# Scheduling mode of the whole kernel and allocation of the hi/lo context tiles in the second attention pass

A Trainium2 kernel in Tile, reviewed for correctness before it was run.

## The reference

~~~python
import numpy as np
import jax
import jax.numpy as jnp
def _softmax(x, axis=-1):
    return jax.nn.softmax(x, axis=axis)
def _gelu(x):
    return jax.nn.gelu(x, approximate=True)
def _silu(x):
    return jax.nn.silu(x)
def _sigmoid(x):
    return jax.nn.sigmoid(x)
def _layernorm(x, axis=-1, eps=1e-05):
    m = jnp.mean(x, axis=axis, keepdims=True)
    v = jnp.var(x, axis=axis, keepdims=True)
    return (x - m) / jnp.sqrt(v + eps)
def _scatter_add(tgt, idx, src, axis=0):
    return tgt.at[idx].add(src)
def _segment_sum(src, seg, n):
    return jax.ops.segment_sum(src, seg, n)
kernel_name = 'mk_perceiver_d1_seqx_r4_b6d09a'
def setup_inputs(seed: int=0):
    np.random.seed(seed)
    _w = jnp.asarray
    def _rec_inputs():
        import jax
        import jax.numpy as jnp
        _rk = jax.random.key(seed)
        x = -0.0003929 + 0.9999 * jax.random.normal(jax.random.fold_in(_rk, 1), (1, 128, 512), jnp.float32)
        _lenS = 128 - jax.random.randint(jax.random.fold_in(_rk, 7), (1,), 0, max(1, 128 // 4) + 1, jnp.int32)
        _lenS2 = 12544 - jax.random.randint(jax.random.fold_in(_rk, 8), (1,), 0, max(1, 12544 // 4) + 1, jnp.int32)
        _ctx_2048P = jax.random.normal(jax.random.fold_in(_rk, 11), (1, 16, 512), jnp.float32)
        _ctx_2048c = jax.random.dirichlet(jax.random.fold_in(_rk, 511), 0.3 * jnp.ones((16,), jnp.float32), (1, 12544))
        _ctx_2048t = jnp.einsum('bsk,bkd->bsd', _ctx_2048c, _ctx_2048P)
        _ctx_2048t = _ctx_2048t * jax.lax.rsqrt(jnp.mean(jnp.square(_ctx_2048t)) + 1e-12) * 0.953939
        ctx_2048 = 2.81802e-05 + 1.00001 * (_ctx_2048t + 0.3 * jax.random.normal(jax.random.fold_in(_rk, 611), (1, 12544, 512), jnp.float32))
        return (x, ctx_2048)
    x, ctx_2048 = _rec_inputs()
    def _L0_xattn_setup():
        import jax, jax.numpy as jnp
        import numpy as np
        B, S, D = (8, 256, 512)
        H, HD = (16, 128)
        key = jax.random.key(seed)
        ks = jax.random.split(key, 6)
        fan_in = 1.0 / np.sqrt(D)
        return {'inputs_q': jax.random.normal(ks[0], (B, S, D), jnp.float32), 'inputs_kv': jax.random.normal(ks[1], (B, S, D), jnp.float32), 'Wq': jax.random.normal(ks[2], (D, H * HD), jnp.float32) * fan_in, 'Wk': jax.random.normal(ks[3], (D, H * HD), jnp.float32) * fan_in, 'Wv': jax.random.normal(ks[4], (D, H * HD), jnp.float32) * fan_in, 'Wo': jax.random.normal(ks[5], (H * HD, D), jnp.float32) * (1.0 / np.sqrt(H * HD))}
    _L0_xattn_all = _L0_xattn_setup()
    _L0_xattn_in = {k: v for k, v in _L0_xattn_all.items() if k in ('Wq', 'Wk', 'Wv', 'Wo')}
    del _L0_xattn_all
    def _L0_attn_setup():
        import jax, jax.numpy as jnp
        import numpy as np
        EPS = 1e-05
        CHUNK = 128
        def lightning_attn(q, k, v, ld, chunk=CHUNK):
            b, n, h, d = q.shape
            nc = n // chunk
            idx = jnp.arange(chunk)
            diff = idx[:, None] - idx[None, :]
            mask = diff >= 0
            D = jnp.exp(ld[:, None, None] * jnp.where(mask, diff, 0)) * mask
            q_decay = jnp.exp(ld[None, :] * (idx + 1)[:, None])
            k_decay = jnp.exp(ld[None, :] * (chunk - 1 - idx)[:, None])
            chunk_decay = jnp.exp(ld * chunk)
            qc = jnp.moveaxis(q.reshape(b, nc, chunk, h, d), 1, 0)
            kc = jnp.moveaxis(k.reshape(b, nc, chunk, h, d), 1, 0)
            vc = jnp.moveaxis(v.reshape(b, nc, chunk, h, d), 1, 0)
            def step(S, inp):
                qb, kb, vb = inp
                scores = jnp.einsum('bchd,bshd->bhcs', qb, kb) * D[None]
                o_intra = jnp.einsum('bhcs,bshd->bchd', scores, vb)
                o_inter = jnp.einsum('bchd,bhde->bche', qb, S) * q_decay[None, :, :, None]
                S_new = chunk_decay[None, :, None, None] * S + jnp.einsum('bshd,bshe->bhde', kb * k_decay[None, :, :, None], vb)
                return (S_new, o_intra + o_inter)
            S0 = jnp.zeros((b, h, d, d), dtype=q.dtype)
            S_final, oc = jax.lax.scan(step, S0, (qc, kc, vc))
            out = jnp.moveaxis(oc, 0, 1).reshape(b, n, h, d)
            return (out, S_final)
        def group_rmsnorm_fused_gate(o, gate, w, num_heads):
            b, n, d = o.shape
            hd = d // num_heads
            o = o * jax.nn.sigmoid(gate)
            og = o.reshape(b, n, num_heads, hd)
            og = og * jax.lax.rsqrt(jnp.mean(og * og, axis=-1, keepdims=True) + EPS)
            return og.reshape(b, n, d) * w
        key = jax.random.key(seed)
        ks = jax.random.split(key, 10)
        B, N, D, H = (2, 1024, 512, 16)
        HD = D // H
        s = 1.0 / np.sqrt(D)
        x = jax.random.normal(ks[0], (B, N, D), dtype=jnp.float32)
        log_decay = -jax.random.uniform(ks[1], (H,), dtype=jnp.float32, minval=0.01, maxval=1.0)
        Wq = jax.random.normal(ks[2], (D, D), dtype=jnp.float32) * s
        Wk = jax.random.normal(ks[3], (D, D), dtype=jnp.float32) * s
        Wv = jax.random.normal(ks[4], (D, D), dtype=jnp.float32) * s
        Wo = jax.random.normal(ks[5], (D, D), dtype=jnp.float32) * s
        Wg1 = jax.random.normal(ks[6], (D, HD), dtype=jnp.float32) * s
        Wg2 = jax.random.normal(ks[7], (HD, D), dtype=jnp.float32) / np.sqrt(HD)
        norm_w = jnp.ones((D,), dtype=jnp.float32)
        return {'x': x, 'log_decay': log_decay, 'Wq': Wq, 'Wk': Wk, 'Wv': Wv, 'Wo': Wo, 'Wg1': Wg1, 'Wg2': Wg2, 'norm_w': norm_w}
    _L0_attn_all = _L0_attn_setup()
    _L0_attn_in = {k: v for k, v in _L0_attn_all.items() if k in ('log_decay', 'Wq', 'Wk', 'Wv', 'Wo', 'Wg1', 'Wg2', 'norm_w')}
    del _L0_attn_all
    def _L0_ffn_setup():
        import jax, jax.numpy as jnp
        import numpy as np
        EPS = 1e-05
        def rms_norm(x):
            return x * jax.lax.rsqrt(jnp.mean(x * x, axis=-1, keepdims=True) + EPS)
        def act_quant(x):
            scale = 127.0 / jnp.clip(jnp.max(jnp.abs(x), axis=-1, keepdims=True), 1e-05)
            q = jnp.clip(jnp.round(x * scale), -128.0, 127.0) / scale
            return x + jax.lax.stop_gradient(q - x)
        def weight_quant(w):
            scale = 1.0 / jnp.clip(jnp.mean(jnp.abs(w)), 1e-05)
            q = jnp.clip(jnp.round(w * scale), -1.0, 1.0) / scale
            return w + jax.lax.stop_gradient(q - w)
        def bitlinear158(x, w, b):
            xq = act_quant(rms_norm(x))
            wq = weight_quant(w)
            return jnp.einsum('bsd,od->bso', xq, wq) + b
        def layer_norm(x, g, b):
            mu = jnp.mean(x, axis=-1, keepdims=True)
            var = jnp.mean((x - mu) ** 2, axis=-1, keepdims=True)
            return (x - mu) * jax.lax.rsqrt(var + EPS) * g + b
        key = jax.random.key(seed)
        ks = jax.random.split(key, 3)
        d, inner = (512, 2048)
        x = jax.random.normal(ks[0], (4, 512, d), dtype=jnp.float32)
        w1 = jax.random.normal(ks[1], (inner, d), dtype=jnp.float32) * 0.02
        b1 = jnp.zeros((inner,), jnp.float32)
        ln_g = jnp.ones((inner,), jnp.float32)
        ln_b = jnp.zeros((inner,), jnp.float32)
        w2 = jax.random.normal(ks[2], (d, inner), dtype=jnp.float32) * 0.02
        b2 = jnp.zeros((d,), jnp.float32)
        return {'x': x, 'w1': w1, 'b1': b1, 'ln_g': ln_g, 'ln_b': ln_b, 'w2': w2, 'b2': b2}
    _L0_ffn_all = _L0_ffn_setup()
    _L0_ffn_in = {k: v for k, v in _L0_ffn_all.items() if k in ('w1', 'b1', 'ln_g', 'ln_b', 'w2', 'b2')}
    del _L0_ffn_all
    return {'x': x, 'ctx_2048': ctx_2048, 'L0_xattn_Wq': _L0_xattn_in['Wq'], 'L0_xattn_Wk': _L0_xattn_in['Wk'], 'L0_xattn_Wv': _L0_xattn_in['Wv'], 'L0_xattn_Wo': _L0_xattn_in['Wo'], 'L0_attn_log_decay': _L0_attn_in['log_decay'], 'L0_attn_Wq': _L0_attn_in['Wq'], 'L0_attn_Wk': _L0_attn_in['Wk'], 'L0_attn_Wv': _L0_attn_in['Wv'], 'L0_attn_Wo': _L0_attn_in['Wo'], 'L0_attn_Wg1': _L0_attn_in['Wg1'], 'L0_attn_Wg2': _L0_attn_in['Wg2'], 'L0_attn_norm_w': _L0_attn_in['norm_w'], 'L0_ffn_w1': _L0_ffn_in['w1'], 'L0_ffn_b1': _L0_ffn_in['b1'], 'L0_ffn_ln_g': _L0_ffn_in['ln_g'], 'L0_ffn_ln_b': _L0_ffn_in['ln_b'], 'L0_ffn_w2': _L0_ffn_in['w2'], 'L0_ffn_b2': _L0_ffn_in['b2']}
def reference(x, ctx_2048, L0_xattn_Wq, L0_xattn_Wk, L0_xattn_Wv, L0_xattn_Wo, L0_attn_log_decay, L0_attn_Wq, L0_attn_Wk, L0_attn_Wv, L0_attn_Wo, L0_attn_Wg1, L0_attn_Wg2, L0_attn_norm_w, L0_ffn_w1, L0_ffn_b1, L0_ffn_ln_g, L0_ffn_ln_b, L0_ffn_w2, L0_ffn_b2):
    import jax
    import jax.numpy as jnp
    def _L0_xattn_ref(inputs_q, inputs_kv, Wq, Wk, Wv, Wo):
        import jax, jax.numpy as jnp
        import numpy as np
        B, S, D = (8, 256, 512)
        H, HD = (16, 128)
        b, sq, _ = inputs_q.shape
        skv = inputs_kv.shape[1]
        q = (inputs_q @ Wq).reshape(b, sq, H, HD) * (1.0 / np.sqrt(HD))
        k = (inputs_kv @ Wk).reshape(b, skv, H, HD)
        v = (inputs_kv @ Wv).reshape(b, skv, H, HD)
        scores = jnp.einsum('bqhd,bkhd->bhqk', q, k)
        attn = jax.nn.softmax(scores, axis=-1)
        ctx = jnp.einsum('bhqk,bkhd->bqhd', attn, v).reshape(b, sq, H * HD)
        return ctx @ Wo
    def _L0_attn_ref(x, log_decay, Wq, Wk, Wv, Wo, Wg1, Wg2, norm_w):
        import jax, jax.numpy as jnp
        import numpy as np
        EPS = 1e-05
        CHUNK = 128
        def lightning_attn(q, k, v, ld, chunk=CHUNK):
            b, n, h, d = q.shape
            nc = n // chunk
            idx = jnp.arange(chunk)
            diff = idx[:, None] - idx[None, :]
            mask = diff >= 0
            D = jnp.exp(ld[:, None, None] * jnp.where(mask, diff, 0)) * mask
            q_decay = jnp.exp(ld[None, :] * (idx + 1)[:, None])
            k_decay = jnp.exp(ld[None, :] * (chunk - 1 - idx)[:, None])
            chunk_decay = jnp.exp(ld * chunk)
            qc = jnp.moveaxis(q.reshape(b, nc, chunk, h, d), 1, 0)
            kc = jnp.moveaxis(k.reshape(b, nc, chunk, h, d), 1, 0)
            vc = jnp.moveaxis(v.reshape(b, nc, chunk, h, d), 1, 0)
            def step(S, inp):
                qb, kb, vb = inp
                scores = jnp.einsum('bchd,bshd->bhcs', qb, kb) * D[None]
                o_intra = jnp.einsum('bhcs,bshd->bchd', scores, vb)
                o_inter = jnp.einsum('bchd,bhde->bche', qb, S) * q_decay[None, :, :, None]
                S_new = chunk_decay[None, :, None, None] * S + jnp.einsum('bshd,bshe->bhde', kb * k_decay[None, :, :, None], vb)
                return (S_new, o_intra + o_inter)
            S0 = jnp.zeros((b, h, d, d), dtype=q.dtype)
            S_final, oc = jax.lax.scan(step, S0, (qc, kc, vc))
            out = jnp.moveaxis(oc, 0, 1).reshape(b, n, h, d)
            return (out, S_final)
        def group_rmsnorm_fused_gate(o, gate, w, num_heads):
            b, n, d = o.shape
            hd = d // num_heads
            o = o * jax.nn.sigmoid(gate)
            og = o.reshape(b, n, num_heads, hd)
            og = og * jax.lax.rsqrt(jnp.mean(og * og, axis=-1, keepdims=True) + EPS)
            return og.reshape(b, n, d) * w
        b, n, d = x.shape
        H = log_decay.shape[0]
        hd = d // H
        q = jax.nn.silu(jnp.einsum('bnd,de->bne', x, Wq).reshape(b, n, H, hd))
        k = jax.nn.silu(jnp.einsum('bnd,de->bne', x, Wk).reshape(b, n, H, hd))
        v = jax.nn.silu(jnp.einsum('bnd,de->bne', x, Wv).reshape(b, n, H, hd))
        o, _ = lightning_attn(q, k, v, log_decay)
        o = o.reshape(b, n, d)
        gate = jnp.einsum('bnk,kd->bnd', jnp.einsum('bnd,dk->bnk', x, Wg1), Wg2)
        o = group_rmsnorm_fused_gate(o, gate, norm_w, H)
        return jnp.einsum('bnd,de->bne', o, Wo)
    def _L0_ffn_ref(x, w1, b1, ln_g, ln_b, w2, b2):
        import jax, jax.numpy as jnp
        import numpy as np
        EPS = 1e-05
        def rms_norm(x):
            return x * jax.lax.rsqrt(jnp.mean(x * x, axis=-1, keepdims=True) + EPS)
        def act_quant(x):
            scale = 127.0 / jnp.clip(jnp.max(jnp.abs(x), axis=-1, keepdims=True), 1e-05)
            q = jnp.clip(jnp.round(x * scale), -128.0, 127.0) / scale
            return x + jax.lax.stop_gradient(q - x)
        def weight_quant(w):
            scale = 1.0 / jnp.clip(jnp.mean(jnp.abs(w)), 1e-05)
            q = jnp.clip(jnp.round(w * scale), -1.0, 1.0) / scale
            return w + jax.lax.stop_gradient(q - w)
        def bitlinear158(x, w, b):
            xq = act_quant(rms_norm(x))
            wq = weight_quant(w)
            return jnp.einsum('bsd,od->bso', xq, wq) + b
        def layer_norm(x, g, b):
            mu = jnp.mean(x, axis=-1, keepdims=True)
            var = jnp.mean((x - mu) ** 2, axis=-1, keepdims=True)
            return (x - mu) * jax.lax.rsqrt(var + EPS) * g + b
        h = jax.nn.silu(bitlinear158(x, w1, b1))
        h = jax.nn.gelu(h, approximate=False)
        h = layer_norm(h, ln_g, ln_b)
        return bitlinear158(h, w2, b2)
    x = x + _L0_xattn_ref(_layernorm(x, axis=-1), ctx_2048, L0_xattn_Wq, L0_xattn_Wk, L0_xattn_Wv, L0_xattn_Wo)
    x = x + _L0_attn_ref(_layernorm(x, axis=-1), L0_attn_log_decay, L0_attn_Wq, L0_attn_Wk, L0_attn_Wv, L0_attn_Wo, L0_attn_Wg1, L0_attn_Wg2, L0_attn_norm_w)
    x = x + _L0_ffn_ref(_layernorm(x, axis=-1), L0_ffn_w1, L0_ffn_b1, L0_ffn_ln_g, L0_ffn_ln_b, L0_ffn_w2, L0_ffn_b2)
    return x
_drawn_inputs = setup_inputs
def setup_inputs(seed=0):
    import zlib
    import numpy as np
    out = dict(_drawn_inputs(seed))
    spreads = {'L0_attn_norm_w': (1.0, 0.2),
     'L0_ffn_b1': (0.0, 0.1),
     'L0_ffn_ln_g': (1.0, 0.2),
     'L0_ffn_ln_b': (0.0, 0.1),
     'L0_ffn_b2': (0.0, 0.1)}
    factors = {}
    for name, (base, spread) in spreads.items():
        noise = np.random.default_rng([zlib.crc32(name.encode()), seed]).standard_normal(out[name].shape)
        drawn = base * np.exp(spread * noise) if base else spread * noise
        out[name] = jnp.asarray(drawn.astype(out[name].dtype))
    for name, factor in factors.items():
        out[name] = (out[name] * factor).astype(out[name].dtype)
    return out
~~~

## The kernel before

This version deadlocked:

~~~text
DeadlockException: Deadlock detected!
Tile wk_257 (needed by I-258, InstDMACopy from kernel.py::115) is waiting for a slot of tag 'wk' (without tag= or offset=, a tile's tag is its name) of pool 'pro' (bufs=3); all of that tag's slots are held by wk_214, wk_218, wk_222.
If the tiles on a line above must be live at the same time, raise bufs= for their tag or give some of them another tag.
  line 596, in kernel: with tile.TileContext(nc, linearize=True) as tc:
~~~

~~~python
from contextlib import ExitStack
import concourse.bass as bass
import concourse.tile as tile
from concourse import bass_isa, mybir
from concourse.masks import make_identity
from concourse._compat import with_exitstack
F32 = mybir.dt.float32
F32R = mybir.dt.float32r
BF16 = mybir.dt.bfloat16
I32 = mybir.dt.int32
AF = mybir.ActivationFunctionType
ALU = mybir.AluOpType
AX = mybir.AxisListType
P = 128
D = 512
NC = D // P
H = 16
HD = 128
LHD = D // H
G = 4
NG = H // G
S = 12544
NP = S // (2 * P)
FF = 2048
NF = FF // P
EPS = 1e-5
MAGIC = 12582912.0
@with_exitstack
def tile_perceiver_layer(
    ctx: ExitStack,
    tc: tile.TileContext,
    x: bass.AP,
    c: bass.AP,
    cT: bass.AP,
    x_wq: bass.AP,
    x_wkT: bass.AP,
    x_wv: bass.AP,
    x_wo: bass.AP,
    log_decay: bass.AP,
    a_wq: bass.AP,
    a_wk: bass.AP,
    a_wv: bass.AP,
    a_wo: bass.AP,
    a_wg1: bass.AP,
    a_wg2: bass.AP,
    a_norm_w: bass.AP,
    w1T: bass.AP,
    b1: bass.AP,
    ln_g: bass.AP,
    ln_b: bass.AP,
    w2T: bass.AP,
    b2: bass.AP,
    out: bass.AP,
):
    nc = tc.nc
    PSUM = bass.MemoryType.PSUM
    const = ctx.enter_context(tc.tile_pool(name="const", bufs=1))
    small = ctx.enter_context(tc.tile_pool(name="small", bufs=8))
    dram = ctx.enter_context(tc.tile_pool(name="dram", bufs=1, space=bass.MemoryType.DRAM))
    x0 = const.tile([P, D], F32, name="x0")
    nc.sync.dma_start(out=x0, in_=x)
    x1 = const.tile([P, D], F32, name="x1")
    ident = const.tile([P, P], F32, name="ident")
    make_identity(nc, ident)
    def col(name):
        return small.tile([P, 1], F32, tag="col_" + name, name=name)
    def row_rsqrt(src, mult=1.0):
        t = small.tile(list(src.shape), F32, tag="rsq", name="rsq")
        nc.vector.tensor_scalar(t, src, mult, EPS, ALU.mult, ALU.add)
        nc.scalar.activation(t, t, AF.Sqrt)
        r = small.tile(list(src.shape), F32, tag="rsr", name="rsr")
        nc.vector.reciprocal(r, t)
        return r
    def layernorm(dst, src, width):
        n = width // 512
        st = small.tile([P, n, 6], F32, tag="bn", name="bn")
        for i in range(n):
            nc.vector.bn_stats(out=st[:, i, :], in_=src[:, i * 512 : (i + 1) * 512])
        mv = small.tile([P, 2], F32, tag="mv", name="mv")
        nc.vector.bn_aggr(out=mv, in_=st)
        r = row_rsqrt(mv[:, 1:2])
        nc.vector.tensor_scalar(dst, src, mv[:, 0:1], r, ALU.subtract, ALU.mult)
    sc_d = [[dram.tile([P, 2, 1024], F32, name=f"sc{i}_{f}") for f in range(2)] for i in range(NP)]
    S1, S2, S3, S4, A11, A12, A22, A21 = range(8)
    B11, B21, B22, T1, T2, T3, T4 = range(7)
    att = ExitStack()
    ctp = att.enter_context(tc.tile_pool(name="ct", bufs=2))
    kqx = ExitStack()
    kqp = kqx.enter_context(tc.tile_pool(name="kq", bufs=1, side="right"))
    kqh = [[kqp.tile([P, 2, 512], F32R, name=f"kqh{f}_{s}") for s in range(7)] for f in range(2)]
    kql = [[kqp.tile([P, 2, 512], F32R, name=f"kql{f}_{s}") for s in range(7)] for f in range(2)]
    def load_ct(i):
        raw = ctp.tile([P, 8, 2, P], F32, tag="raw", name="ctr", bufs=1)
        nc.sync.dma_start(out=raw[:, A11:, :, :], in_=cT[i])
        return raw
    def split_ct(raw):
        r = lambda s: raw[:, s, :, :]
        nc.vector.tensor_tensor(r(S1), r(A21), r(A22), ALU.add)
        nc.vector.tensor_tensor(r(S3), r(A11), r(A21), ALU.subtract)
        nc.vector.tensor_tensor(r(S2), r(S1), r(A11), ALU.subtract)
        nc.vector.tensor_tensor(r(S4), r(A12), r(S2), ALU.subtract)
        hi = ctp.tile([P, 7, 2, P], F32R, tag="hi", name="cth")
        lo = ctp.tile([P, 7, 2, P], F32R, tag="lo", name="ctl")
        nc.scalar.copy(hi, raw[:, :7, :, :])
        nc.vector.tensor_tensor(lo, raw[:, :7, :, :], hi, ALU.subtract)
        return hi, lo
    with tc.tile_pool(name="pro", bufs=3) as pro, tc.tile_pool(name="pro1", bufs=1) as pro1, tc.tile_pool(
        name="ps_pro", bufs=2, space=PSUM
    ) as ps_pro:
        def load_w(h2):
            hs = slice(h2 * 256, (h2 + 1) * 256)
            wq = pro.tile([P, NC, 256], F32, tag="wq", name="wq")
            nc.sync.dma_start(out=wq, in_=x_wq[:, hs].rearrange("(c p) e -> p c e", p=P))
            wk = pro.tile([P, 2, D], F32, tag="wk", name="wk")
            nc.sync.dma_start(out=wk, in_=x_wkT[hs, :].rearrange("(h p) d -> p h d", p=P))
            return wq, wk
        ws = [load_w(h2) for h2 in range(3)]
        raw0 = load_ct(0)
        xn = pro.tile([P, D], F32, tag="qT", name="xn", bufs=2)
        layernorm(xn, x0, D)
        xnT = pro1.tile([P, NC, P], F32, name="xnT")
        pt = ps_pro.tile([P, NC, P], F32, tag="q", name="pt")
        for i in range(NC):
            nc.tensor.transpose(pt[:, i, :], xn[:, i * P : (i + 1) * P], ident)
        nc.vector.tensor_copy(xnT, pt)
        def project_q(wq):
            pq = ps_pro.tile([P, 2, P], F32, tag="q", name="pq")
            for j in range(2):
                for cc in range(NC):
                    nc.tensor.matmul(
                        pq[:, j, :],
                        lhsT=wq[:, cc, j * HD : (j + 1) * HD],
                        rhs=xnT[:, cc, :],
                        start=(cc == 0),
                        stop=(cc == NC - 1),
                    )
            qT = pro.tile([P, 2, P], F32, tag="qT", name="qT", bufs=2)
            nc.scalar.mul(qT, pq, HD**-0.5)
            return qT
        def project_k(h2, wk, qT, rawb):
            pk = ps_pro.tile([P, 2, 2, 256], F32, tag="k", name="pk")
            for cc in range(NC):
                for j in range(2):
                    nc.tensor.matmul(
                        pk[:, cc // 2, cc % 2, j * P : (j + 1) * P],
                        lhsT=wk[:, j, cc * P : (cc + 1) * P],
                        rhs=qT[:, j, :],
                        start=True,
                        stop=True,
                    )
            g, o = h2 // 2 % 2, h2 % 2 * 256
            nc.scalar.copy(rawb[:, :, g, :, o : o + 256], pk)
        def operands(f, rawb):
            b11, b12, b21, b22 = (rawb[:, a, b, :, :] for a in range(2) for b in range(2))
            def put(s, v):
                hi, lo = kqh[f][s], kql[f][s]
                nc.scalar.copy(hi, v)
                nc.vector.tensor_tensor(lo, v, hi, ALU.subtract)
            put(B11, b11)
            t1 = ctp.tile([P, 2, 512], F32, tag="hi", name="t1")
            nc.vector.tensor_tensor(t1, b12, b11, ALU.subtract)
            t2 = ctp.tile([P, 2, 512], F32, tag="lo", name="t2")
            nc.vector.tensor_tensor(t2, b22, t1, ALU.subtract)
            put(T2, t2)
            nc.vector.tensor_tensor(t2, b21, t2, ALU.subtract)
            put(T1, t1)
            nc.vector.tensor_tensor(t1, b22, b12, ALU.subtract)
            put(T3, t1)
            put(B21, b21)
            put(T4, t2)
            put(B22, b22)
        qT = project_q(ws[0][0])
        for h2 in range(8):
            if h2 + 3 < 8:
                ws.append(load_w(h2 + 3))
            nxt = project_q(ws[h2 + 1][0]) if h2 + 1 < 8 else None
            if h2 % 4 == 0:
                rawb = pro1.tile([P, 2, 2, 2, 512], F32, tag="rawb", name="rawb")
            project_k(h2, ws[h2][1], qT, rawb)
            qT = nxt
            if h2 % 4 == 3:
                operands(h2 // 4, rawb)
            if h2 == 3:
                cur = split_ct(raw0)
    mbp = att.enter_context(tc.tile_pool(name="mb", bufs=1))
    mb = [mbp.tile([P, 1024], F32, name=f"mb{f}") for f in range(2)]
    iop = att.enter_context(tc.tile_pool(name="io", bufs=3))
    p1 = ExitStack()
    mxp = p1.enter_context(tc.tile_pool(name="mx", bufs=1))
    mx = [mxp.tile([P, 1024], F32, name=f"mx{f}") for f in range(2)]
    tmp = p1.enter_context(tc.tile_pool(name="tmp", bufs=1))
    psx = ExitStack()
    ps_s = psx.enter_context(tc.tile_pool(name="ps_s", bufs=8, space=PSUM))
    def scores(i, f, hi, lo):
        def product(ps, a, b, first):
            n = 0
            for cc in range(2):
                for lt, rt in ((lo, kqh), (hi, kql), (hi, kqh)):
                    nc.tensor.matmul(
                        ps, lhsT=lt[:, a, cc, :], rhs=rt[f][b][:, cc, :], start=(first and n == 0), stop=(n == 5),
                        skip_group_check=True,
                    )
                    n += 1
            return ps
        def bank():
            return ps_s.tile([P, 512], F32, tag="s", name="ps")
        so = iop.tile([P, 2, 1024], F32, tag="io", name="so")
        c11, c12, c21, c22 = (so[:, j, b * 512 : (b + 1) * 512] for j in range(2) for b in range(2))
        p1s = tmp.tile([P, 512], F32, tag="p1", name="p1s")
        u2 = tmp.tile([P, 512], F32, tag="u2", name="u2")
        u3 = tmp.tile([P, 512], F32, tag="u3", name="u3")
        p1 = product(bank(), A11, B11, True)
        nc.scalar.copy(p1s, p1)
        p6 = product(bank(), S2, T2, True)
        nc.vector.tensor_tensor(u2, p6, p1s, ALU.add)
        p7 = product(bank(), S3, T3, True)
        nc.vector.tensor_tensor(u3, p7, u2, ALU.add)
        p5 = product(bank(), S1, T1, True)
        nc.vector.tensor_tensor(c22, p5, u3, ALU.add)
        p4 = product(bank(), A22, T4, True)
        nc.vector.tensor_tensor(c21, p4, u3, ALU.add)
        product(p1, A12, B21, False)
        nc.scalar.copy(c11, p1)
        product(p5, S4, B22, False)
        def finish():
            nc.vector.tensor_tensor(c12, p5, u2, ALU.add)
            if i == 0:
                nc.vector.tensor_tensor(mx[f], so[:, 0, :], so[:, 1, :], ALU.max)
            else:
                for j in range(2):
                    nc.vector.tensor_tensor(mx[f], mx[f], so[:, j, :], ALU.max)
            nc.sync.dma_start(out=sc_d[i][f], in_=so)
        return finish
    units = [(i, f) for i in range(NP - 2) for f in range(2)]
    units += [(i, f) for f in range(2) for i in (NP - 2, NP - 1)]
    cts = {0: cur}
    last = None
    for i, f in units:
        if i + 1 not in cts and i + 1 < NP:
            raw = load_ct(i + 1)
        last = scores(i, f, *cts[i])
        if (i, f) != units[-1]:
            last()
        if i + 1 not in cts and i + 1 < NP and (f == 1 or i == NP - 2):
            cts[i + 1] = split_ct(raw)
        if (i, f) == (NP - 1, 0):
            nc.gpsimd.partition_all_reduce(mb[0], mx[0], P, bass_isa.ReduceOp.max)
    kqx.close()
    prx = ExitStack()
    prp = prx.enter_context(tc.tile_pool(name="pr", bufs=2, side="right", reuse_waits="tile"))
    def load_pair(i, f):
        si = iop.tile([P, 2, 1024], F32, tag="io", name="si")
        nc.sync.dma_start(out=si, in_=sc_d[i][f])
        raw = ctp.tile([P, 2, D], F32, tag="raw", name="cr", bufs=1)
        nc.sync.dma_start(out=raw, in_=c[i])
        hi = ctp.tile([P, 2, D], F32R, tag="hi", name="ch")
        lo = ctp.tile([P, 2, D], F32R, tag="lo", name="cl")
        return si, hi, lo, raw
    def split_pair(si, hi, lo, raw):
        nc.scalar.copy(hi, raw)
        nc.vector.tensor_tensor(lo, raw, hi, ALU.subtract)
    def soften(si, j, f):
        s = si[:, j, :]
        nc.vector.tensor_tensor(s, s, mb[f], ALU.subtract)
        nc.scalar.activation(s, s, AF.Exp)
        ph = prp.tile([P, 1024], F32R, tag="ph", name="ph")
        nc.scalar.copy(ph, s)
        return s, ph
    def split(pr, ph):
        pl = prp.tile([P, 1024], F32R, tag="pl", name="pl")
        nc.vector.tensor_tensor(pl, pr, ph, ALU.subtract)
        return pl
    def weigh(pu, j, ch, cl, ph, pl, first, last):
        for b in range(2):
            for cc in range(NC):
                cs = slice(cc * P, (cc + 1) * P)
                bs = slice(b * 512, (b + 1) * 512)
                for n, (lt, rt) in enumerate(((cl, ph), (ch, pl), (ch, ph))):
                    nc.tensor.matmul(
                        pu[b][cc], lhsT=lt[:, j, cs], rhs=rt[:, bs], start=(first and n == 0), stop=(last and n == 2)
                    )
    steps = [(f, i, j) for f in range(2) for i in range(NP) for j in range(2)]
    pairs, soft = {}, {}
    def prefetch(k):
        if k < len(steps):
            f, i, j = steps[k]
            if j == 0:
                pairs[f, i] = load_pair(i, f)
    def start(k):
        if k < len(steps):
            f, i, j = steps[k]
            if j == 0:
                split_pair(*pairs[f, i])
            soft[k] = soften(pairs[f, i][0], j, f)
    prefetch(0)
    start(0)
    last()
    psx.close()
    nc.gpsimd.partition_all_reduce(mb[1], mx[1], P, bass_isa.ReduceOp.max)
    p1.close()
    keep = ExitStack()
    keepp = keep.enter_context(tc.tile_pool(name="keep", bufs=1))
    uT = [keepp.tile([P, NC, 1024], F32, name=f"uT{f}") for f in range(2)]
    lsum = [keepp.tile([P, 1024], F32, name=f"lsum{f}") for f in range(2)]
    rl = [keepp.tile([P, 1024], F32, name=f"rl{f}") for f in range(2)]
    with tc.tile_pool(name="ps_u", bufs=1, space=PSUM, reuse_waits="tile") as ps_u:
        prefetch(2)
        for k, (f, i, j) in enumerate(steps):
            first, last = i == 0 and j == 0, i == NP - 1 and j == 1
            pr, ph = soft.pop(k)
            pl = split(pr, ph)
            start(k + 1)
            prefetch(k + 3)
            if first:
                pu = [[ps_u.tile([P, 512], F32, name=f"pu{b}_{cc}") for cc in range(NC)] for b in range(2)]
                nc.vector.tensor_copy(lsum[f], pr)
            else:
                nc.vector.tensor_tensor(lsum[f], lsum[f], pr, ALU.add)
            weigh(pu, j, pairs[f, i][1], pairs[f, i][2], ph, pl, first, last)
            if last:
                for b in range(2):
                    for cc in range(NC):
                        dst = uT[f][:, cc, b * 512 : (b + 1) * 512]
                        if cc % 2 == 0:
                            nc.vector.tensor_copy(dst, pu[b][cc])
                        else:
                            nc.scalar.copy(dst, pu[b][cc])
                nc.gpsimd.partition_all_reduce(rl[f], lsum[f], P, bass_isa.ReduceOp.add)
            if i == 2 and j == 0 and f == 1:
                nc.vector.reciprocal(rl[0], rl[0])
    nc.vector.reciprocal(rl[1], rl[1])
    prx.close()
    wpool = ctx.enter_context(tc.tile_pool(name="w", bufs=4, side="right"))
    ps_s = ctx.enter_context(tc.tile_pool(name="ps_o", bufs=1, space=PSUM))
    ps_t = ctx.enter_context(tc.tile_pool(name="ps_t", bufs=2, space=PSUM))
    ps_v = ctx.enter_context(tc.tile_pool(name="ps_v", bufs=2, space=PSUM))
    ps_m = ctx.enter_context(tc.tile_pool(name="ps_m", bufs=2, space=PSUM))
    def by_cols(w, g):
        t = wpool.tile([P, NC, 512], F32, tag="w", name="w")
        nc.sync.dma_start(out=t, in_=w[:, g * 512 : (g + 1) * 512].rearrange("(c p) e -> p c e", p=P))
        return t
    def by_rows(w, g):
        t = wpool.tile([P, 4, D], F32, tag="w", name="w")
        nc.sync.dma_start(out=t, in_=w[g * 512 : (g + 1) * 512, :].rearrange("(h p) d -> p h d", p=P))
        return t
    def transpose_into(dst, src, n):
        for i0 in range(0, n, 4):
            k = min(4, n - i0)
            pt = ps_t.tile([P, 4, P], F32, tag="t", name="pt")
            for i in range(k):
                nc.tensor.transpose(pt[:, i, :], src[:, (i0 + i) * P : (i0 + i + 1) * P], ident)
            if (i0 // 4) % 2 == 0:
                nc.vector.tensor_copy(dst[:, i0 : i0 + k, :], pt[:, :k, :])
            else:
                nc.scalar.copy(dst[:, i0 : i0 + k, :], pt[:, :k, :])
    po = ps_s.tile([P, 2, 512], F32, tag="s", name="po")
    with tc.tile_pool(name="heads", bufs=2) as heads:
        cTs = {}
        def values(g):
            f, b = g // 2, g % 2
            wv = by_cols(x_wv, g)
            pc = ps_m.tile([P, G, P], F32, tag="m", name="pc")
            for j in range(G):
                for cc in range(NC):
                    nc.tensor.matmul(
                        pc[:, j, :],
                        lhsT=wv[:, cc, j * HD : (j + 1) * HD],
                        rhs=uT[f][:, cc, b * 512 + j * P : b * 512 + (j + 1) * P],
                        start=(cc == 0),
                        stop=(cc == NC - 1),
                    )
            cTs[g] = heads.tile([P, G, P], F32, tag="cT", name="cTg")
            nc.vector.tensor_tensor(
                cTs[g].rearrange("p a b -> p (a b)"), pc.rearrange("p a b -> p (a b)"),
                rl[f][:, b * 512 : (b + 1) * 512], ALU.mult,
            )
        def outs(g):
            wo = by_rows(x_wo, g)
            for j in range(G):
                h = g * G + j
                nc.tensor.matmul(po[:, 0, :], lhsT=cTs[g][:, j, :], rhs=wo[:, j, :], start=(h == 0), stop=(h == H - 1))
        for g in range(NG + 1):
            if g < NG:
                values(g)
            if g > 0:
                outs(g - 1)
    nc.vector.tensor_tensor(x1, po[:, 0, :], x0, ALU.add)
    keep.close()
    att.close()
    post = ctx.enter_context(tc.tile_pool(name="post", bufs=1))
    a_w = [by_rows(w, 0) for w in (a_wq, a_wk, a_wv, a_wo)]
    wg1 = post.tile([P, NC, P], F32, name="wg1")
    nc.gpsimd.memset(wg1, 0.0)
    nc.sync.dma_start(out=wg1[:, :, :LHD], in_=a_wg1.rearrange("(c p) k -> p c k", p=P))
    wg2 = post.tile([P, D], F32, name="wg2")
    nc.gpsimd.memset(wg2, 0.0)
    nc.sync.dma_start(out=wg2[:LHD, :], in_=a_wg2)
    ld = post.tile([P, H], F32, name="ld")
    nc.sync.dma_start(out=ld, in_=log_decay.partition_broadcast(P))
    w1 = [post.tile([P, FF], F32, name=f"w1_{i}") for i in range(NC)]
    for i in range(NC):
        nc.sync.dma_start(out=w1[i], in_=w1T[i * P : (i + 1) * P, :])
    w2 = [post.tile([P, 4, D], F32, name=f"w2_{i}") for i in range(4)]
    for i in range(4):
        nc.sync.dma_start(out=w2[i], in_=w2T[i * 512 : (i + 1) * 512, :].rearrange("(f p) d -> p f d", p=P))
    rows = {}
    rpool = ctx.enter_context(tc.tile_pool(name="rows", bufs=1))
    for name, ap, n in (("nw", a_norm_w, D), ("b2", b2, D), ("b1", b1, FF), ("lg", ln_g, FF), ("lb", ln_b, FF)):
        rows[name] = rpool.tile([P, n], F32, name="row_" + name)
        nc.sync.dma_start(out=rows[name], in_=ap.partition_broadcast(P))
    di = post.tile([P, P], I32, name="di")
    nc.gpsimd.iota(di, pattern=[[1, P]], base=0, channel_multiplier=-1)
    df = post.tile([P, P], F32, name="df")
    nc.vector.tensor_copy(df, di)
    nc.vector.tensor_scalar_max(df, df, 0.0)
    decay = post.tile([P, H, P], F32, tag="decay_h", name="decay")
    for h in range(H):
        nc.scalar.activation(decay[:, h, :], df, AF.Exp, scale=ld[:, h : h + 1])
    nc.gpsimd.affine_select(
        out=decay, in_=decay, pattern=[[0, H], [1, P]], compare_op=ALU.is_ge, fill=0.0, base=0, channel_multiplier=-1
    )
    work = ctx.enter_context(tc.tile_pool(name="work", bufs=1, side="right"))
    ones = post.tile([P, P], F32, name="ones")
    nc.gpsimd.memset(ones, 1.0)
    def weight_quant(tiles, engine, name):
        parts = post.tile([P, 2, 2], F32, name=name + "_parts")
        for i, t in enumerate(tiles):
            nc.vector.tensor_reduce(
                parts[:, i // 2, i % 2 : i % 2 + 1], t, AX.XY if len(t.shape) == 3 else AX.X, ALU.add,
                apply_absolute_value=True,
            )
        part = post.tile([P, 2], F32, name=name + "_part")
        nc.vector.tensor_reduce(part, parts, AX.X, ALU.add)
        pt = ps_v.tile([P, 2], F32, tag="v", name="pt")
        nc.tensor.matmul(pt, lhsT=ones, rhs=part, start=True, stop=True)
        m = post.tile([P, 1], F32, name=name + "_m")
        nc.vector.tensor_reduce(m, pt, AX.X, ALU.add)
        nc.vector.tensor_scalar(m, m, 1.0 / (FF * D), EPS, ALU.mult, ALU.max)
        s = post.tile([P, 1], F32, name=name + "_s")
        nc.vector.reciprocal(s, m)
        for t in tiles:
            engine.tensor_scalar(t, t, s, MAGIC, ALU.mult, ALU.add)
            engine.tensor_scalar(t, t, MAGIC + 1.0, MAGIC - 1.0, ALU.min, ALU.max)
            engine.tensor_scalar(t, t, -MAGIC, 1.0, ALU.add, ALU.mult)
        return m
    m1 = weight_quant(w1, nc.vector, "wq1")
    m2 = weight_quant(w2, nc.gpsimd, "wq2")
    wq, wk, wv, wo = a_w
    xa = work.tile([P, D], F32, tag="xa", name="xa")
    layernorm(xa, x1, D)
    xaT = work.tile([P, NC, P], F32, tag="xaT", name="xaT")
    transpose_into(xaT, xa, NC)
    def project_T(w):
        pp = ps_m.tile([P, NC, P], F32, tag="m", name="pp")
        for e in range(NC):
            for cc in range(NC):
                nc.tensor.matmul(
                    pp[:, e, :],
                    lhsT=w[:, cc, e * P : (e + 1) * P],
                    rhs=xaT[:, cc, :],
                    start=(cc == 0),
                    stop=(cc == NC - 1),
                )
        return pp
    def project(lhsT, w, n):
        pp = ps_v.tile([P, D], F32, tag="v", name="pp")
        for i in range(n):
            nc.tensor.matmul(pp, lhsT=lhsT[:, i, :], rhs=w[:, i, :], start=(i == 0), stop=(i == n - 1))
        return pp
    qd = post.tile([P, NC, 4, P], F32, name="qd")
    nc.gpsimd.memset(qd, 0.0)
    pq = project_T(wq)
    for r in range(4):
        rr = slice(r * LHD, (r + 1) * LHD)
        nc.scalar.activation(qd[rr, :, r, :], pq[rr, :, :], AF.Silu)
    kT = work.tile([P, NC, P], F32, tag="kT", name="kT")
    nc.scalar.activation(kT, project_T(wk), AF.Silu)
    v = work.tile([P, D], F32, tag="v", name="v")
    nc.scalar.activation(v, project(xaT, wv, NC), AF.Silu)
    pg = ps_m.tile([P, P], F32, tag="m", name="pg")
    for cc in range(NC):
        nc.tensor.matmul(pg, lhsT=wg1[:, cc, :], rhs=xaT[:, cc, :], start=(cc == 0), stop=(cc == NC - 1))
    g1T = work.tile([P, P], F32, tag="g1T", name="g1T")
    nc.vector.tensor_copy(g1T, pg)
    pgate = ps_v.tile([P, D], F32, tag="v", name="pgate")
    nc.tensor.matmul(pgate, lhsT=g1T, rhs=wg2, start=True, stop=True)
    gate = work.tile([P, D], F32, tag="gate", name="gate")
    nc.scalar.activation(gate, pgate, AF.Sigmoid)
    po2 = ps_s.tile([P, 2, 512], F32, tag="s", name="po2")
    for e in range(NC):
        psc = ps_m.tile([P, 4, P], F32, tag="m", name="psc")
        nc.tensor.matmul(psc, lhsT=kT[:, e, :], rhs=qd[:, e, :, :], start=True, stop=True)
        sc = work.tile([P, 4, P], F32, tag="sc", name="sc", bufs=2)
        nc.vector.tensor_tensor(sc, psc, decay[:, 4 * e : 4 * e + 4, :], ALU.mult)
        for r in range(4):
            cs = slice((4 * e + r) * LHD, (4 * e + r + 1) * LHD)
            nc.tensor.matmul(po2[:, 0, cs], lhsT=sc[:, r, :], rhs=v[:, cs], start=True, stop=True)
    og = work.tile([P, D], F32, tag="og", name="og")
    nc.vector.tensor_tensor(og, po2[:, 0, :], gate, ALU.mult)
    sq = work.tile([P, D], F32, tag="sq", name="sq")
    nc.vector.tensor_tensor(sq, og, og, ALU.mult)
    ss = small.tile([P, H], F32, tag="ss", name="ss")
    nc.vector.tensor_reduce(ss, sq.rearrange("p (h e) -> p h e", h=H), AX.X, ALU.add)
    rg = row_rsqrt(ss, 1.0 / LHD)
    ogh = og.rearrange("p (h e) -> p h e", h=H)
    nc.vector.tensor_tensor(ogh, ogh, rg.unsqueeze(2).broadcast_to([P, H, LHD]), ALU.mult)
    nc.vector.tensor_tensor(og, og, rows["nw"], ALU.mult)
    ogT = work.tile([P, NC, P], F32, tag="ogT", name="ogT")
    transpose_into(ogT, og, NC)
    x2 = post.tile([P, D], F32, name="x2")
    nc.vector.tensor_tensor(x2, project(ogT, wo, NC), x1, ALU.add)
    def rms_quant(y, width, m, name):
        sq = work.tile([P, width], F32, tag="hT", name="qsq")
        sm = col("sm")
        nc.scalar.activation(sq, y, AF.Square, accum_out=sm)
        r = row_rsqrt(sm, 1.0 / width)
        nc.vector.tensor_scalar_mul(y, y, r)
        am = col("am")
        nc.vector.tensor_reduce(am, y, AX.X, ALU.max, apply_absolute_value=True)
        nc.vector.tensor_scalar_max(am, am, EPS)
        s = col("s")
        nc.vector.reciprocal(s, am)
        nc.vector.tensor_scalar_mul(s, s, 127.0)
        nc.vector.tensor_scalar(y, y, s, MAGIC, ALU.mult, ALU.add)
        nc.vector.tensor_scalar(y, y, MAGIC + 127.0, MAGIC - 128.0, ALU.min, ALU.max)
        nc.vector.tensor_scalar_add(y, y, -MAGIC)
        dq = col("dq")
        nc.vector.tensor_scalar(dq, am, m, 1.0 / 127.0, ALU.mult, ALU.mult)
        return dq
    xf = work.tile([P, D], F32, tag="xa", name="xf")
    layernorm(xf, x2, D)
    dq1 = rms_quant(xf, D, m1, "q1")
    xfT = work.tile([P, NC, P], F32, tag="xaT", name="xfT")
    transpose_into(xfT, xf, NC)
    hb = post.tile([P, FF], F32, tag="decay_h", name="hb")
    for f in range(4):
        fs = slice(f * 512, (f + 1) * 512)
        ph = ps_m.tile([P, 512], F32, tag="m", name="ph")
        for cc in range(NC):
            nc.tensor.matmul(ph, lhsT=xfT[:, cc, :], rhs=w1[cc][:, fs], start=(cc == 0), stop=(cc == NC - 1))
        nc.vector.scalar_tensor_tensor(hb[:, fs], ph, dq1, rows["b1"][:, fs], ALU.mult, ALU.add)
        nc.scalar.activation(hb[:, fs], hb[:, fs], AF.Silu)
        nc.scalar.activation(hb[:, fs], hb[:, fs], AF.Gelu)
    layernorm(hb, hb, FF)
    nc.vector.tensor_tensor(hb, hb, rows["lg"], ALU.mult)
    nc.vector.tensor_tensor(hb, hb, rows["lb"], ALU.add)
    dq2 = rms_quant(hb, FF, m2, "q2")
    hT = work.tile([P, NF, P], F32, tag="hT", name="hT")
    transpose_into(hT, hb, NF)
    py = ps_v.tile([P, D], F32, tag="v", name="py")
    for f in range(NF):
        nc.tensor.matmul(py, lhsT=hT[:, f, :], rhs=w2[f // 4][:, f % 4, :], start=(f == 0), stop=(f == NF - 1))
    y = work.tile([P, D], F32, tag="y", name="y")
    nc.vector.scalar_tensor_tensor(y, py, dq2, rows["b2"], ALU.mult, ALU.add)
    nc.vector.tensor_tensor(y, y, x2, ALU.add)
    nc.sync.dma_start(out=out, in_=y)
def kernel(
    x, ctx_2048, L0_xattn_Wq, L0_xattn_Wk, L0_xattn_Wv, L0_xattn_Wo, L0_attn_log_decay, L0_attn_Wq, L0_attn_Wk,
    L0_attn_Wv, L0_attn_Wo, L0_attn_Wg1, L0_attn_Wg2, L0_attn_norm_w, L0_ffn_w1, L0_ffn_b1, L0_ffn_ln_g,
    L0_ffn_ln_b, L0_ffn_w2, L0_ffn_b2,
):
    import numpy as np
    import concourse.bacc as bacc
    from concourse.bass_utils import run_bass_kernel_spmd
    context = np.asarray(ctx_2048)[0].reshape(NP, P, 2, NC, P)
    given = {
        "x": np.asarray(x)[0],
        "c": context.reshape(NP, P, 2, D),
        "cT": context.transpose(0, 4, 2, 3, 1).reshape(NP, P, 4, 2, P)[:, :, [0, 1, 3, 2]],
        "x_wq": L0_xattn_Wq,
        "x_wkT": np.asarray(L0_xattn_Wk).T,
        "x_wv": L0_xattn_Wv,
        "x_wo": L0_xattn_Wo,
        "log_decay": L0_attn_log_decay,
        "a_wq": L0_attn_Wq,
        "a_wk": L0_attn_Wk,
        "a_wv": L0_attn_Wv,
        "a_wo": L0_attn_Wo,
        "a_wg1": L0_attn_Wg1,
        "a_wg2": L0_attn_Wg2,
        "a_norm_w": L0_attn_norm_w,
        "w1T": np.asarray(L0_ffn_w1).T,
        "b1": L0_ffn_b1,
        "ln_g": L0_ffn_ln_g,
        "ln_b": L0_ffn_ln_b,
        "w2T": np.asarray(L0_ffn_w2).T,
        "b2": L0_ffn_b2,
    }
    nc = bacc.Bacc("TRN2", target_bir_lowering=False, num_devices=1)
    arrays, args = {}, []
    for name, a in given.items():
        a = np.ascontiguousarray(a)
        arrays[f"in_{name}_dram"] = a
        args.append(nc.dram_tensor(f"in_{name}_dram", a.shape, mybir.dt.from_np(a.dtype), kind="ExternalInput").ap())
    args.append(nc.dram_tensor("out_0_dram", (P, D), F32, kind="ExternalOutput").ap())
    with tile.TileContext(nc, linearize=True) as tc:
        tile_perceiver_layer(tc, *args)
    r = run_bass_kernel_spmd(nc, [arrays], core_ids=[0])
    return r.results[0]["out_0_dram"].reshape(1, P, D)
~~~

## The change

The kernel computes one Perceiver layer: cross-attention over 12544 context rows, a decayed linear attention and a ternary-weight FFN. The change returns instruction ordering to the Tile scheduler, so prefetches written ahead of the work that frees their slot can wait while other engines proceed. It also splits pair handling: `load_pair` only starts the two DMAs, and `split_pair` creates the float32r hi/lo halves where they are first written and returns them through a `halves` table used by `weigh`.

~~~diff
--- before.py
+++ after.py
@@ -252,14 +252,15 @@
         si = iop.tile([P, 2, 1024], F32, tag="io", name="si")
         nc.sync.dma_start(out=si, in_=sc_d[i][f])
         raw = ctp.tile([P, 2, D], F32, tag="raw", name="cr", bufs=1)
         nc.sync.dma_start(out=raw, in_=c[i])
+        return si, raw
+    def split_pair(si, raw):
         hi = ctp.tile([P, 2, D], F32R, tag="hi", name="ch")
         lo = ctp.tile([P, 2, D], F32R, tag="lo", name="cl")
-        return si, hi, lo, raw
-    def split_pair(si, hi, lo, raw):
         nc.scalar.copy(hi, raw)
         nc.vector.tensor_tensor(lo, raw, hi, ALU.subtract)
+        return hi, lo
     def soften(si, j, f):
         s = si[:, j, :]
         nc.vector.tensor_tensor(s, s, mb[f], ALU.subtract)
         nc.scalar.activation(s, s, AF.Exp)
@@ -279,9 +280,9 @@
                     nc.tensor.matmul(
                         pu[b][cc], lhsT=lt[:, j, cs], rhs=rt[:, bs], start=(first and n == 0), stop=(last and n == 2)
                     )
     steps = [(f, i, j) for f in range(2) for i in range(NP) for j in range(2)]
-    pairs, soft = {}, {}
+    pairs, halves, soft = {}, {}, {}
     def prefetch(k):
         if k < len(steps):
             f, i, j = steps[k]
             if j == 0:
@@ -289,9 +290,9 @@
     def start(k):
         if k < len(steps):
             f, i, j = steps[k]
             if j == 0:
-                split_pair(*pairs[f, i])
+                halves[f, i] = split_pair(*pairs[f, i])
             soft[k] = soften(pairs[f, i][0], j, f)
     prefetch(0)
     start(0)
     last()
@@ -315,9 +316,9 @@
                 pu = [[ps_u.tile([P, 512], F32, name=f"pu{b}_{cc}") for cc in range(NC)] for b in range(2)]
                 nc.vector.tensor_copy(lsum[f], pr)
             else:
                 nc.vector.tensor_tensor(lsum[f], lsum[f], pr, ALU.add)
-            weigh(pu, j, pairs[f, i][1], pairs[f, i][2], ph, pl, first, last)
+            weigh(pu, j, *halves[f, i], ph, pl, first, last)
             if last:
                 for b in range(2):
                     for cc in range(NC):
                         dst = uT[f][:, cc, b * 512 : (b + 1) * 512]
@@ -592,8 +593,8 @@
         a = np.ascontiguousarray(a)
         arrays[f"in_{name}_dram"] = a
         args.append(nc.dram_tensor(f"in_{name}_dram", a.shape, mybir.dt.from_np(a.dtype), kind="ExternalInput").ap())
     args.append(nc.dram_tensor("out_0_dram", (P, D), F32, kind="ExternalOutput").ap())
-    with tile.TileContext(nc, linearize=True) as tc:
+    with tile.TileContext(nc) as tc:
         tile_perceiver_layer(tc, *args)
     r = run_bass_kernel_spmd(nc, [arrays], core_ids=[0])
     return r.results[0]["out_0_dram"].reshape(1, P, D)
~~~

## The check

The check is the build for the chip, then a run in the instruction-level simulator with its race detector on. The run must end, and the outputs must be finite and agree with the reference within bounds. The ways it can end:

A. it passes
B. a data race: two accesses to the same memory (SBUF, PSUM or DRAM) that nothing orders, a PSUM bank conflict among them
C. a semaphore race: a wait that different increments can meet, or an increment or clear that is not ordered with a wait and can change what the wait sees
D. deadlock or hang: instructions wait on each other for ever, whether the build finds the cycle, the simulator stops, or the run times out
E. NaN or inf turns up in an output or on the way
F. wrong values: finite, but they differ from the reference by more than the check allows
G. a read of memory that was never written or still holds another tile's data, or an access out of bounds
H. the build refuses the kernel: no space, an operand or instruction that the hardware rules do not allow, or a check of the builder such as low-precision accumulation
I. the chip stops the program with an error

## The review, before the run

The riskiest question is whether a slot cycle remains.

**wk, 3 slots.** `ws.append(load_w(h2 + 3))` stands before `project_k(h2, ws[h2][1], qT, rawb)`. Load h2+3 therefore needs the slot of wk h2, whose last reader comes later in the code. In strict program order that cannot be met. Without `linearize=True` the blocked DMA may wait while `project_k(h2)` runs. That work needs only `qT`, the already loaded wk, a `pk` slot and `rawb`, and none of these depends on wk h2+3. No cycle remains. The wq slot for h2+3 is freed by `project_q` one step earlier.

If every other tag fits in program order, reordering cannot deadlock it, because first writes within a tag keep their order. The counts are:
- `qT`, 2 slots: xn and qT0, then qT1 after xn dies. qT(h2+2) waits for `project_k(h2)`, which precedes it.
- `rawb`, 1 slot: the second is first written at h2=4, after `operands(0, rawb)`.
- `raw`, 1 slot: `load_ct(i + 1)` runs at both f=0 and f=1. The first copy is never read, so this costs a DMA and nothing else. In pass two, `prefetch(k + 3)` follows `start(k + 1)`, which has read the old raw.
- `hi`/`lo`, 2 slots: t1/t2 of `operands` are dead before cth1. The last two context tiles are both live through the final four units, and both are finished in code before `start(0)`. At k=1 `start(2)` holds ch0 and ch1. At k=3 ch2 takes the slot of ch0, whose last reader is `weigh` at k=1.
- `io`, 3 slots: the last `so` is closed by `last()` before `prefetch(2)`. At k=1 si0, si1 and si2 are live, exactly three. si3 at k=3 follows the last read of si0.
- `ph`, 2 slots: ph(k) and ph(k+1). `pl` needs one.
- `w`, 4 slots: four `a_w` tiles at the end, with all earlier ones dead.

**Changed plumbing.** `split_pair(*pairs[f, i])` receives (si, raw). `weigh(pu, j, *halves[f, i], ph, pl, first, last)` binds ch=hi and cl=lo, as before. Every `halves[f, i]` is made at j=0 by `start` before use. Prefetch covers k=0, k=2, then 4, 6, … from odd k, so no pair is missing. A slot is given at first write, so moving the `tile()` calls does not change lifetimes.

**PSUM.** The pools take 6, 8, 8 and 8 banks. `p1` and `p5` are read before their second, non-start product, and Tile orders that hazard. The PSUM page of the Trainium skill says a start clears bits over the whole bank and quadrants. No two accumulation groups are open in one bank here, because the j groups in `pq` and `pc` run one after another.

**Pool reuse.** `last()` reads p5, u2 and mx before `psx.close()` and `p1.close()`. `kqx.close()` follows the final scores. The least trusted place is the handover from `ps_s` to `ps_u`, and from `kq` to `pr`, under `reuse_waits="tile"`. With free ordering, early pass-two work may overlap the last scores. Each new tile must then wait for the old tile in its bytes, and all those old accesses precede it in the code.

**Space.** pro+pro1 is 47104 bytes per partition, and mb+io+mx+tmp is also 47104. With 114688 for kq, 36864 for ct and about 8 KB of constants, the peak is about 207 KB. The SBUF page of the Trainium skill gives about 208 KiB (212992 bytes) usable, so it fits.

**DRAM.** `units` writes all 98 `sc_d` tiles, and each read goes through a tracked tile.

**Numerics.** The Winograd signs check: `t2 = b21 - t2` negates T4, and `c21` adds it. Token order i·256+2p+j agrees between `c` and `cT`. mb is the maximum of the very scores exponentiated, so exp stays at most 1. Three float32r products keep close to fp32. The MAGIC rounding and clipping match the reference. S1 to S4 are written before `raw[:, :7]` is read.

Chances: A 84%, B 3%, C 1%, D 5%, E 1%, F 3%, G 1%, H 1%, I 1%.

Forecast: A.

## The result

The version passed the check.

## Why

**What failed before.** The earlier try names the waiter and the holders. Tile and instruction numbers share a counter (`wk_257`, then `I-258`), and one `load_w` call uses four: two tiles and two DMAs. `wk_214`, `wk_218` and `wk_222` stand four apart, so they come from three calls in a row. Only `ws = [load_w(h2) for h2 in range(3)]` makes those.

In code order the three holders come first. Next comes the waiter `wk_257`, the fourth wk, from `ws.append(load_w(h2 + 3))` at h2=0. Last comes `project_k(h2, ws[h2][1], qT, rawb)`, whose read of the first wk would free a slot. The last line of the message shows that the context was opened with `linearize=True`: with program order fixed, the waiter could not let the freeing reader pass.

**Why it holds now.** With `tile.TileContext(nc)`, the blocked load may wait while other ready work runs. `project_k(0)` needs the first wk, `qT`, a `pk` slot and `rawb`, and none of them depends on the fourth wk. The same holds on each later trip.

**Pass-two halves.** `split_pair` now makes `hi` and `lo` and returns them. `halves[f, i]` is set at j=0 by `start`, before `weigh(pu, j, *halves[f, i], ph, pl, first, last)` uses it. A slot is given at the first write, and the first writes in `split_pair` did not move. By that rule this edit changes no slot order. Returning `lo, hi` instead would make the three products hi·ph, lo·pl and lo·ph. The hi·pl term would be lost, giving a finite loss of precision (not run).

**Two slots for `hi` and `lo`.** The final four units alternate between NP-2 and NP-1, so both context tiles stay live. With one slot, the tile of NP-1 would wait for unit (NP-2, 1). That unit's PSUM tiles of tag `s` are first written after those of (NP-1, 0), which needs the tile of NP-1. That would be a real cycle, which free ordering cannot undo (not run).

**Single-slot `raw`.** `start(k + 1)` stands before `prefetch(k + 3)`, so `split_pair` has read one pair's raw tile before the next DMA overwrites it.

**PSUM.** `p1` and `p5` are read and then extended by `product(p1, A12, B21, False)` and `product(p5, S4, B22, False)`. Each fills its own 2 KiB bank, so another product's start cannot clear its bits. If two such tiles shared a bank, a start in one could make the later non-start product in the other overwrite its sum.

**Handover between passes.** `last()` stands before `psx.close()`, and `p1.close()` follows the reduction that reads `mx[1]`. The race detector accepted the reuse of these bytes with free ordering.

**What the evidence does not settle.** The two edits were made together. No run has `linearize=True` removed with the old `load_pair`, or the new `split_pair` with `linearize=True` kept. The earlier version never ran, so the numerics rest on this one pass, and the margin to the bounds is not shown.

## On a chip

Nothing shown compares the simulator with a chip on float32r rounding or on the activation tables. The ScalarE activation page of the Trainium skill reports exp off by up to 165 ULP on [1,2). The code rounds activations to integer steps with `MAGIC`, so a value near a tie could land one step away on a chip.

## The review in hindsight

The forecast was right. The deciding step was: "Without `linearize=True` the blocked DMA may wait while `project_k(h2)` runs." The review backed it by listing what `project_k` needs and finding nothing that depends on the waiting wk. It then counted `qT`, `rawb`, `raw`, `hi`/`lo`, `io`, `ph`, `pl` and `w`, so removing the fixed order was not accepted on trust. It did not count the live tiles of the remaining tags, such as `p1`, `u2` and `u3` of `tmp`, the PSUM tags and those of `work`. It also saw that moving the `tile()` calls changes no lifetime.

One small flaw is in the space check. It calls about 207 KB the peak but sums only the two early phases. The last phase holds w 32768, post about 89700, rows 28672 and work 31232 bytes, about 190 KB with the constants. The conclusion stands, but the review did not show that sum.

A second small inaccuracy is "`load_ct(i + 1)` runs at both f=0 and f=1". That holds up to i = NP-3. At NP-2 it loads once, because `split_ct` follows in the same unit. Neither slip affects the result.

## What to carry to other kernels

When a prefetch stands in code ahead of the work that frees its slot, ask whether the ordering mode lets that work overtake it. Under linear order, such a prefetch beyond the slot count deadlocked here. When order is relaxed, list what the freeing work itself needs, and check that nothing in the list depends on the waiting tile. Then count the live tiles of every other tag, because free ordering cannot undo a true cycle.
